# Flamingo-style block: cross-attention, expert mixture, second attention and quantised feed-forward

A Trainium2 kernel in raw Bass, and a series of changes to it. Each change is traced through the code, then its result is given.

The kernel keeps all 32 tiles of `x` in SBUF and runs four stages on them: a gated cross-attention, a mixture of experts over 8 chunks of 512 tokens, a second cross-attention and a feed-forward with scaled 8-bit operands and a squared ReLU. Each engine has its own instruction stream; `sweep` and `chunks` unroll the first and last steps and `tiles` the first two, and each puts the rest in a `Fori` loop. PE multiplies and transposes into eight PSUM banks, ACT and DVE empty the banks, Pool builds masked keys and values and the LayerNorm scale, and SP moves data. Many buffers come in pairs picked by parity. Counting semaphores order the engines: a wait for count n stands for the n-th increment of its producer, and a DMA counts 16.

## The inputs

The reference program's inputs, by name, type and shape:

~~~text
x: float32 [64, 64, 256]
ctx_512: float32 [64, 64, 64]
g_xattn: float32 [2]
g_ffn: float32 [2]
L0_ffn_gate_w: float32 [64, 256]
L0_ffn_gu_w: float32 [64, 128, 256]
L0_ffn_dp_w: float32 [64, 256, 64]
L0_ffn_sh_gate_w: float32 [64, 256]
L0_ffn_sh_up_w: float32 [64, 256]
L0_ffn_sh_down_w: float32 [256, 64]
L0_ffn_sh_gate1_w: float32 [1, 256]
L1_xattn_Wc: float32 [256, 256]
L1_xattn_bc: float32 [256]
L1_ffn_w_fc: float32 [1024, 256]
L1_ffn_w_proj: float32 [256, 1024]
~~~

## The kernel

This version passes the check below. Parts that the changes do not touch are left out, as marked.

~~~python
import numpy as np
import concourse.bass as bass
from concourse import mybir
ALU = mybir.AluOpType
ACT = mybir.ActivationFunctionType
AX = mybir.AxisListType
F32 = mybir.dt.float32
F16 = mybir.dt.float16
BF16 = mybir.dt.bfloat16
RMAX = bass.bass_isa.ReduceOp.max
P = 128
B, S, H = 64, 64, 256
C = 64
NT = B * S // P
G = 4
E, I = 64, 64
NPAIR = E // 2
CH = 512
NCH = B * S // CH
TPC = CH // P
KT = H // P
FF = 1024
NF = FF // P
PW = KT * 2 * P + H
SMW = 4 * 64
EPS = 1e-5
FP8_MAX = 448.0
GRID = float(2 ** 20)
FLOOR = 1.5 * 2.0 ** 14
LAYERS = ((8, 8), (4, 16))
def const_columns():
    at, out = 0, {}
    for name, width in (("ident", P), ("mask0", 8), ("mask1", 4), ("neg0", 8), ("neg1", 4),
                        ("vmask0", 4 * C), ("vmask1", 2 * C), ("ones0", 4 * 8), ("ones1", 2 * 4)):
        out[name] = (at, width)
        at += width
    return out, at
# ... lines 38 to 41 left out
    def put(name, block):
        a, w = cols[name]
        t[:, a:a + w] = block.reshape(P, w)
# ... lines 45 to 51 left out
        put(f"vmask{layer}", np.arange(C)[None, None, :] // d == head)
        put(f"ones{layer}", np.arange(nk)[None, None, :] == head)
    return t
def selectors():
    r = np.arange(P)[:, None] % E
    return (r == np.arange(NPAIR * P)[None, :] // I).astype(np.float16)
def known(t):
    return isinstance(t, int)
def stand_alone(eng, side):
    eng.sem_inc(side, 1)
def inside(t):
    return not known(t) or 0 <= t < NT
def past(t, n):
    return not known(t) or t >= n
def sweep(eng, step):
    for t in range(-3, 4):
        step(t, t % 2)
    with eng.Fori(4, NT - 5, 2) as t:
        step(t, 0)
        step(t + 1, 1)
    for t in range(NT - 4, NT + 1):
        step(t, t % 2)
def chunks(eng, body):
    body(0, False, True)
    with eng.Fori(1, NCH - 1) as c:
        body(c, True, True)
    body(NCH - 1, True, False)
def tiles(eng, n, body):
    body(0, 0)
    body(1, 1)
    with eng.Fori(2, n - 1, 2) as t:
        body(t, 0)
        body(t + 1, 1)
def flamingo_block(nc, x_in, ctx, ctxT, gates, consts, sel_in, wpairs, wsmall, wshdown, wc_in, bc_in, wfc_in, wproj_in, out):
    sb = lambda name, shape, dt=F32: nc.alloc_sbuf_tensor(name, shape, dt)
# ... lines 87 to 91 left out
    WH = region[:, 0:NPAIR * PW].rearrange("p (n w) -> p n w", w=PW)
    WL = region[:, NPAIR * PW:2 * NPAIR * PW].rearrange("p (n w) -> p n w", w=PW)
    V = sb("V", [P, B, C])
    KH = sb("KH", [P, B, S], F16)
    KL = sb("KL", [P, B, S], F16)
# ... lines 97 to 128 left out
    XG = [carve([G, C + W0]) for _ in range(2)]
# ... lines 130 to 133 left out
    VD = [carve([2, 4 * W0]) for _ in range(2)]
    EX = [carve([512]) for _ in range(4)]
    PVS = carve([G, P])
    RC = carve([G, 8])
    ON = [carve([H]) for _ in range(2)]
# ... lines 139 to 141 left out
    ONT = [carve([KT, P]) for _ in range(2)]
    used[0] = 0
    XN = carve([H])
    XNH, XNL = carve([KT, CH], F16), carve([KT, CH], F16)
    XCH, XCL = carve([KT, CH], F16), carve([KT, CH], F16)
    WNT, WCT = carve([CH], F16), carve([CH], F16)
    LG, MR, EXL, MK, WU = carve([E]), carve([E]), carve([E]), carve([E]), carve([E])
    WD = carve([2, E])
    V8, NV, SU, RI = carve([8]), carve([1]), carve([1]), carve([1])
    SL = [carve([CH]) for _ in range(2)]
    IN = [carve([CH]) for _ in range(2)]
    IH = [carve([CH], F16) for _ in range(3)]
    IL = [carve([CH], F16) for _ in range(3)]
    SG = carve([CH])
    DT = carve([KT, CH])
    sel = carve([NPAIR, P], F16)
    used[0] = 0
    R = [carve([CH]) for _ in range(2)]
    HS = [carve([CH]) for _ in range(2)]
    CC = [carve([2 * CH]) for _ in range(2)]
    UU = [carve([2 * CH]) for _ in range(2)]
    XD = [carve([H]) for _ in range(2)]
    YO = [carve([H]) for _ in range(2)]
    AM, AP1, HM, FS = carve([NT]), carve([4]), carve([NCH * NF]), carve([24])
    fr = region[:, :].bitcast(F32)
    XF = fr[:, 0:KT * NT * P].rearrange("p (k n) -> p k n", k=KT)
    WF = fr[:, 8192:8192 + KT * FF]
    WP = fr[:, 10240:10240 + NF * H]
# ... lines 170 to 176 left out
    bank = [nc.alloc_psum_tensor(f"bank{n}", [P, 512], F32) for n in range(8)]
    def cv(name):
        a, w = cols[name]
        return cst[:, a:a + w]
# ... lines 181 to 192 left out
    A = [{n: sem(f"{n}{layer}") for n in names} for layer in range(2)]
    KF = region[:, NPAIR * PW * 2 - 2 * B * S:].bitcast(F32)
    smf = region[:, NPAIR * PW * 2 - 2 * B * S - 2 * (KT * SMW + H):NPAIR * PW * 2 - 2 * B * S].bitcast(F32)
    STAT_BASE = [0, NT, 2 * NT, 3 * NT]
    xv = x_in.rearrange("(n p) h -> p n h", p=P)
    ov = out.rearrange("(n p) h -> p n h", p=P)
    def tile_x(t):
        return x[:, bass.ds(t, 1), :].rearrange("p a h -> p (a h)") if not known(t) else x[:, t, :]
    def attention_shape(layer):
        nk, d = LAYERS[layer]
        return nk, d, nk // 2, C + nk, G * nk * S // 512, nk // 4
# ... lines 204 to 207 left out
    M = {n: sem("m_" + n) for n in mnames}
    ST = NPAIR + 1
    fnames = ("tp_ready", "xf_ready", "am_done", "amx", "ams", "amr", "c_done", "u_done", "x8_ready", "w8_ready", "abs_ready", "hm_done", "hmx",
              "hr", "fs", "h_ready", "r_ready", "hs_ready", "hc_done", "hu_done", "h8_ready", "y_ready", "y_done", "wamx", "was")
    F = {n: sem("f_" + n) for n in fnames}
    with nc.Block() as block:
        @block.sync
        def _(sp):
            sp.dma_start(cst[:, :], consts).then_inc(d_small, 16)
            for n, g in enumerate(gates):
                sp.dma_start(gate[:, 2 * n:2 * n + 2], g.rearrange("(a d) -> a d", a=1).to_broadcast([P, 2])).then_inc(d_small, 16)
            sp.dma_start(KF[0:C, :], ctxT).then_inc(d_kt, 16)
            sp.dma_start(KF[C:P, :], ctxT).then_inc(d_kt, 16)
            sp.dma_start(x[:, 0:4, :], xv[:, 0:4, :]).then_inc(d_xa, 16)
            for half in range(2):
                sp.dma_start(V[half * S:(half + 1) * S, :, :], ctx.rearrange("b t c -> t b c")).then_inc(d_ctx, 16)
            sp.dma_start(x[:, 4:NT, :], xv[:, 4:NT, :]).then_inc(d_xb, 16)
            sp.dma_start(smf[:, 0:KT * SMW], wsmall).then_inc(d_wsm, 16)
            sp.dma_start(smf[0:I, KT * SMW:KT * SMW + H], wshdown).then_inc(d_wsm, 16)
            for n in range(2):
                sp.dma_start(stage[n], wpairs[:, n, :]).then_inc(d_w, 16)
                sp.wait_ge(d_w, 16 * (n + 1))
            with sp.Fori(2, NPAIR - 1, 2) as n:
                for j in range(2):
                    sp.wait_ge(wlo_done, n + j - 1)
                    stand_alone(sp, side_s)
                    sp.dma_start(stage[j], wpairs[:, bass.ds(n + j, 1), :].rearrange("p a w -> p (a w)")).then_inc(d_w, 16)
                    sp.wait_ge(d_w, 16 * (n + j + 1))
                    stand_alone(sp, side_s)
            sp.wait_ge(A[0]["x_done"], NT)
            sp.wait_ge(wlo_done, NPAIR)
            sp.dma_start(sel.rearrange("p n m -> p (n m)"), sel_in).then_inc(d_sel, 16)
            sp.wait_ge(M["dn_done"], NCH * ST)
            sp.dma_start(wc, wc_in).then_inc(d_late, 16)
            sp.dma_start(bc, bc_in.rearrange("(a d) -> a d", a=1).to_broadcast([P, H])).then_inc(d_late, 16)
            sp.dma_start(WF, wfc_in).then_inc(d_wf, 16)
            sp.dma_start(WP, wproj_in).then_inc(d_wp, 16)
            with sp.Fori(0, NT - 1, 2) as t:
                for j in range(2):
                    sp.wait_ge(F["y_done"], t + j + 1)
                    stand_alone(sp, side_s)
                    sp.dma_start(ov[:, bass.ds(t + j, 1), :].rearrange("p a h -> p (a h)"), YO[j]).then_inc(stored[j], 16)
            for j in range(2):
                sp.wait_ge(stored[j], 16 * (NT // 2))
        @block.gpsimd
        def _(pool):
            pool.memset(neghalf[:, :], -0.5).then_inc(half_set, 1)
            pool.memset(epsilon[:, :], EPS).then_inc(half_set, 1)
            pool.wait_ge(half_set, 2)
            def rstd(t, j, layer):
                n = STAT_BASE[layer] + t + 1
                pool.wait_ge(ln_mv, n)
                pool.tensor_tensor(ve[:, j, :], mv[:, j, 1:2], epsilon[:, :], ALU.add).then_inc(ln_ve, 1)
                pool.wait_ge(ln_ve, n)
                pool.tensor_tensor(rs[:, j, :], ve[:, j, :], neghalf[:, :], ALU.pow).then_inc(ln_rs, 1)
            def attention(layer, a):
                nk, d, npair, w, _, _ = attention_shape(layer)
                mask, neg = cv(f"mask{layer}"), cv(f"neg{layer}")
                vmask, ones = cv(f"vmask{layer}"), cv(f"ones{layer}")
                if layer == 0:
                    pool.wait_ge(d_small, 16 * 3)
                else:
                    pool.wait_ge(M["ft_done"], NT)
                for j in range(2):
                    for b in range(2):
                        pool.tensor_copy(VD[j][:, b, 0:npair * w].rearrange("p (n w) -> p n w", w=w)[:, :, C:w],
                                         ones.rearrange("p (n k) -> p n k", k=nk)).then_inc(a["vd_set"], 1)
                def step(t, j):
                    if inside(t + 3):
                        rstd(t + 3, 1 - j, 0 if layer == 0 else 2)
                    if inside(t + 2):
                        if past(t, 0):
                            pool.wait_ge(a["sc_ready"], (t + 1) * 2 * (nk // 4))
                        if layer == 0 and known(t) and t == -2:
                            pool.wait_ge(kv_ready, 2)
                            pool.wait_ge(sm_ready, 2)
                        for b in range(2):
                            for dst, keys, m in ((KD1[j], KH, mask), (KD2[j], KL, neg)):
                                pool.tensor_tensor(dst[:, b, 0:nk * S].rearrange("p (k t) -> p k t", k=nk),
                                                   keys[:, bass.ds((t + 2) * 2 + b, 1), :].to_broadcast([P, nk, S]),
                                                   m.unsqueeze(2).to_broadcast([P, nk, S]), ALU.mult).then_inc(a["kd_ready"], 1)
                        if past(t, 0):
                            pool.wait_ge(a["pv_ready"], t + 1)
                        if layer == 0 and known(t) and t == -2:
                            pool.wait_ge(d_ctx, 32)
                        for b in range(2):
                            pool.tensor_tensor(VD[j][:, b, 0:npair * w].rearrange("p (n w) -> p n w", w=w)[:, :, 0:C],
                                               V[:, bass.ds((t + 2) * 2 + b, 1), :].to_broadcast([P, npair, C]),
                                               vmask.rearrange("p (n c) -> p n c", c=C), ALU.mult).then_inc(a["vd_ready"], 1)
                    if layer == 0 and inside(t):
                        pool.wait_ge(d_w, 16 * (t + 1))
                        hi = WH[:, bass.ds(t, 1), :].rearrange("p a w -> p (a w)")
                        lo = WL[:, bass.ds(t, 1), :].rearrange("p a w -> p (a w)")
                        pool.tensor_copy(hi, stage[j]).then_inc(whi_done, 1)
                        pool.wait_ge(whi_done, t + 1)
                        pool.tensor_tensor(lo, stage[j], hi, ALU.subtract).then_inc(wlo_done, 1)
                sweep(pool, step)
            attention(0, A[0])
            def low(n, s):
                pool.wait_ge(M["ih_ready"], n)
                pool.tensor_tensor(IL[s % 3], IN[s % 2], IH[s % 3], ALU.subtract).then_inc(M["il_ready"], 1)
            for t in range(TPC):
                rstd(t, t % 2, 1)
            def chunk(c, back, ahead):
                for s in range(ST):
                    low(c * ST + s + 1, s)
                    if ahead and s % 8 == 0 and s < NPAIR:
                        i = s // 8
                        rstd((c + 1) * TPC + i, i % 2, 1)
# ... lines 317 to 323 left out
            def rounded(c, j):
                if past(c, 2):
                    pool.wait_ge(F["y_ready"], (c - 1) * TPC)
                for f in range(NF):
                    pool.wait_ge(F["hu_done"], c * NF + f + 1)
                    pool.tensor_tensor(H8[j][:, f, :], UU[f % 2][:, 0:CH], CC[f % 2][:, 0:CH], ALU.subtract).then_inc(F["h8_ready"], 1)
            tiles(pool, NCH, rounded)
        @block.scalar
        def _(act):
            act.wait_ge(d_small, 16 * 3)
            act.activation(tg[:, :], gate[:, :], ACT.Tanh).then_inc(tanh_done, 1)
            act.wait_ge(d_kt, 32)
            act.copy(KH[:, :, :].rearrange("p b t -> p (b t)"), KF).then_inc(kt_hi, 1)
            def attention(layer, a):
                nk, d, npair, w, nmx, nsc = attention_shape(layer)
                def exps(t, j, u):
                    n = t * 2 * nsc + u
                    back = 4 // (2 * nsc)
                    if past(t, back):
                        act.wait_ge(a["pv_ready"], t - back + 1)
                    act.wait_ge(a["sc_ready"], n + 1)
                    act.activation(EX[(u + (0 if nsc == 2 else 2 * j)) % 4], bank[4 + u % 2][:, :], ACT.Exp,
                                   scale=d ** -0.5).then_inc(a["ex_ready"], 1)
                def step(t, j):
                    if inside(t + 1):
                        if past(t, 1):
                            act.wait_ge(a["sc_ready"], t * 2 * nsc)
                        act.wait_ge(a["t1_ready"], t + 2)
                        act.copy(Q1[1 - j], bank[0][:, :].rearrange("p (g s) -> p g s", g=G)).then_inc(a["q_hi"], 1)
                    if inside(t):
                        for u in range(nsc):
                            exps(t, j, u)
                    if layer == 1 and inside(t - 1):
                        act.wait_ge(a["ont_ready"], t)
                        act.copy(ONT[1 - j], bank[7][:, 0:H].rearrange("p (k t) -> p k t", k=KT)).then_inc(a["onts_ready"], 1)
                    if inside(t):
                        for u in range(nsc, 2 * nsc):
                            exps(t, j, u)
                    if inside(t + 1):
                        act.wait_ge(a["t2_ready"], t + 2)
                        act.copy(Q2[1 - j][0:w], bank[1][0:w, :].rearrange("p (g s) -> p g s", g=G)).then_inc(a["q2_ready"], 1)
                    if inside(t):
                        act.wait_ge(a["pv_ready"], t + 1)
                        if past(t, 1):
                            act.wait_ge(a["ot_ready"], t)
                        act.copy(PVS[0:w].rearrange("p g (b s) -> p g b s", b=2),
                                 bank[6][0:w, :].rearrange("p (b g s) -> p g b s", b=2, g=G)).then_inc(a["pvs_ready"], 1)
                sweep(act, step)
            attention(0, A[0])
            def prep(t, i):
                cols_i = slice(i * P, (i + 1) * P)
                def turn():
                    act.wait_ge(M["tp_ready"], t + 1)
                    act.copy(XNH[:, :, cols_i], bank[7][:, 0:H].rearrange("p (k t) -> p k t", k=KT)).then_inc(M["xt_hi"], 1)
                def exp():
                    act.wait_ge(M["nv_done"], t + 1)
                    act.activation(EXL, LG, ACT.Exp, bias=NV).then_inc(M["ex_done"], 1)
                def weights():
                    act.wait_ge(M["wt_ready"], t + 1)
                    act.copy(WNT[:, cols_i], bank[7][:, 0:P]).then_inc(M["wt_hi"], 1)
                return turn, exp, weights
            act.wait_ge(A[0]["x_done"], NT)
# ... lines 386 to 388 left out
            def chunk(c, back, ahead):
                base = c * ST
                def silu(s):
                    rows = P if s < NPAIR else I
                    act.wait_ge(M["g_ready"], base + s + 1)
                    if back or s >= 2:
                        act.wait_ge(M["in_ready"], base + max(s - 1, 0))
                    act.activation(SL[s % 2][0:rows, :], bank[s % 2][0:rows, :], ACT.Silu).then_inc(M["sl_ready"], 1)
                def high(s):
                    rows = P if s < NPAIR else I
                    act.wait_ge(M["in_ready"], base + s + 1)
                    if back or s >= 3:
                        act.wait_ge(M["dn_done"], base + s - 2)
                    act.copy(IH[s % 3][0:rows, :], IN[s % 2][0:rows, :]).then_inc(M["ih_ready"], 1)
                for s in range(ST):
                    if s == NPAIR:
# ... lines 405 to 426 left out
            def keep(t, j):
                act.wait_ge(F["tp_ready"], t + 1)
                act.copy(XF[:, :, bass.ds(t * P, P)], bank[j][:, 0:H].rearrange("p (k t) -> p k t", k=KT)).then_inc(F["xf_ready"], 1)
            tiles(act, NT, keep)
            act.wait_ge(F["ams"], 4)
# ... lines 432 to 436 left out
            for src, at, width in todo:
                for m in range(width // (2 * CH)):
                    if n >= 2:
                        act.wait_ge(F["x8_ready"], n - 1)
                    act.activation(CC[n % 2], src[:, m * 2 * CH:(m + 1) * 2 * CH], ACT.Abs, scale=FS[:, at:at + 1]).then_inc(F["abs_ready"], 1)
                    n += 1
            act.wait_ge(F["fs"], 1)
            def squares(c, j):
                def square(f):
                    n = c * NF + f
                    act.wait_ge(F["r_ready"], n + 1)
                    if past(c, 1) or f >= 2:
                        act.wait_ge(F["hu_done"], n - 1)
                    act.activation(HS[f % 2], R[f % 2], ACT.Square).then_inc(F["hs_ready"], 1)
                for f in range(NF):
                    if past(c, 1) or f >= 2:
                        act.wait_ge(F["hs_ready"], c * NF + f - 1)
                    act.wait_ge(F["h_ready"], NCH * NF + c * NF + f + 1)
                    act.activation(R[f % 2], bank[f % 4][:, :], ACT.Relu, scale=FS[:, 16:17]).then_inc(F["r_ready"], 1)
                    if f:
                        square(f - 1)
                square(NF - 1)
            tiles(act, NCH, squares)
        @block.vector
        def _(dve):
            dve.wait_ge(kt_hi, 1)
            dve.tensor_tensor(KL[0:C, :, :].rearrange("p b t -> p (b t)"), KF[0:C, :], KH[0:C, :, :].rearrange("p b t -> p (b t)"),
                              ALU.subtract).then_inc(kv_ready, 1)
            dve.memset(KL[C:P, :, :].rearrange("p b t -> p (b t)"), 1.0).then_inc(kv_ready, 1)
            dve.wait_ge(d_wsm, 32)
            dve.tensor_copy(small_h[:, :, :].rearrange("p k w -> p (k w)"), smf[:, 0:KT * SMW]).then_inc(sm_hi, 1)
            dve.tensor_copy(shd_h[:, :], smf[0:I, KT * SMW:KT * SMW + H]).then_inc(sm_hi, 1)
# ... lines 469 to 471 left out
            dve.tensor_tensor(shd_l[:, :], smf[0:I, KT * SMW:KT * SMW + H], shd_h[:, :], ALU.subtract).then_inc(sm_ready, 1)
            def stats(t, j, layer):
                n = STAT_BASE[layer] + t + 1
                dve.bn_stats(st[:, j, :], tile_x(t)).then_inc(ln_stats, 1)
                dve.wait_ge(ln_stats, n)
                stand_alone(dve, side_v)
                dve.bn_aggr(mv[:, j, :], st[:, j, :]).then_inc(ln_mv, 1)
            def norm(t, j, layer, dst, src):
                dve.wait_ge(ln_rs, STAT_BASE[layer] + t + 1)
                for d in dst[:-1]:
                    dve.tensor_scalar(d, src, mv[:, j, 0:1], rs[:, j, :], ALU.subtract, ALU.mult).then_inc(ln_twice, 1)
                dve.tensor_scalar(dst[-1], src, mv[:, j, 0:1], rs[:, j, :], ALU.subtract, ALU.mult).then_inc(ln_out, 1)
            def attention(layer, a):
                nk, d, npair, w, nmx, nsc = attention_shape(layer)
                gpu = G // nmx
                ln = 0 if layer == 0 else 2
                if layer == 0:
                    dve.wait_ge(tanh_done, 1)
                else:
                    dve.wait_ge(M["ft_done"], NT)
                    dve.wait_ge(d_late, 16 * 2)
                    dve.tensor_scalar(bcg, bc, tg[:, 1:2], None, ALU.mult).then_inc(bcg_done, 1)
                    dve.wait_ge(bcg_done, 1)
                def heads(ap):
                    return ap.rearrange("p (k g d) -> p g k d", g=G, d=d)
                def maxima(t, j, u):
                    n = t * nmx + u + 1
                    dve.wait_ge(a["mx_ready"], n)
                    dve.tensor_reduce(XG[j][:, u * gpu:(u + 1) * gpu, 2 * C:C + w],
                                      bank[2 + u % 2][:, :].rearrange("p (g k t) -> p g k t", g=gpu, t=S),
                                      AX.X, ALU.max).then_inc(a["mx_done"], 1)
                def step(t, j):
                    if inside(t + 1):
                        dve.wait_ge(a["q_hi"], t + 2)
                        dve.tensor_tensor(Q1[1 - j][C:P], bank[0][C:P, :].rearrange("p (g s) -> p g s", g=G),
                                          Q1[1 - j][C:P], ALU.subtract).then_inc(a["q_ready"], 1)
                    if inside(t - 1):
                        o = bank[7][:, 0:G * w].rearrange("p (g w) -> p g w", g=G)
                        dve.wait_ge(a["ot_ready"], t)
                        dve.reciprocal(RC[:, :, 0:nk], o[:, :, C:w]).then_inc(a["rc_done"], 1)
                        dve.wait_ge(a["rc_done"], t)
                        if layer == 1 and past(t, 3):
                            dve.wait_ge(a["ont_ready"], t - 2)
                        for g in range(G):
                            dve.tensor_tensor(heads(ON[1 - j])[:, g], o[:, g, 0:C].rearrange("p (k d) -> p k d", d=d),
                                              RC[:, g, 0:nk].unsqueeze(2).to_broadcast([P, nk, d]), ALU.mult).then_inc(a["on_ready"], 1)
                    if inside(t + 1):
                        for u in range(nmx // 2):
                            maxima(t + 1, 1 - j, u)
                    if inside(t + 3):
                        if layer == 0 and known(t) and t == -3:
                            dve.wait_ge(d_xa, 16)
                        if layer == 0 and known(t) and t == 1:
                            dve.wait_ge(d_xb, 16)
                        stats(t + 3, 1 - j, ln)
                    if inside(t - 1) and layer == 0:
                        dve.wait_ge(a["on_ready"], G * t)
                        dve.scalar_tensor_tensor(tile_x(t - 1), ON[1 - j], tg[:, 0:1], tile_x(t - 1), ALU.mult, ALU.add).then_inc(a["x_done"], 1)
                    if inside(t + 1):
                        for u in range(nmx // 2, nmx):
                            maxima(t + 1, 1 - j, u)
                    if inside(t + 2):
                        if past(t, 0):
                            dve.wait_ge(a["t2_ready"], t + 1)
                        norm(t + 2, j, ln, [XG[j][:, :, r * C:(r + 1) * C].rearrange("p g (k d) -> p g k d", d=d) for r in range(2)],
                             heads(tile_x(t + 2)))
                    if inside(t - 1) and layer == 1:
                        dve.wait_ge(a["y_ready"], t)
                        dve.scalar_tensor_tensor(tile_x(t - 1), bank[7][:, 0:H], tg[:, 1:2], tile_x(t - 1), ALU.mult, ALU.add).then_inc(a["y_read"], 1)
                        dve.wait_ge(a["y_read"], t)
                        dve.tensor_tensor(tile_x(t - 1), tile_x(t - 1), bcg, ALU.add).then_inc(a["x_done"], 1)
                sweep(dve, step)
            attention(0, A[0])
            dve.wait_ge(A[0]["x_done"], NT)
            dve.wait_ge(wlo_done, NPAIR)
            def prep(t, i):
                cols_i = slice(i * P, (i + 1) * P)
                def measure():
                    stats(t, i % 2, 1)
                def normalise():
                    if past(t, 1):
                        dve.wait_ge(M["tp_ready"], t)
                    norm(t, i % 2, 1, [XN], tile_x(t))
                def turn():
                    dve.wait_ge(M["xt_hi"], t + 1)
                    dve.tensor_tensor(XNL[:, :, cols_i], bank[7][:, 0:H].rearrange("p (k t) -> p k t", k=KT),
                                      XNH[:, :, cols_i], ALU.subtract).then_inc(M["xt_ready"], 1)
                def route():
# ... lines 560 to 564 left out
                    dve.wait_ge(M["v8_done"], t + 1)
                    dve.tensor_scalar(NV, V8[:, 0:1], -1.0, None, ALU.mult).then_inc(M["nv_done"], 1)
                    dve.match_replace(MR, V8, LG, -3.0e38).then_inc(M["mr_done"], 1)
                    dve.wait_ge(M["mr_done"], t + 1)
                    dve.tensor_tensor(MK, MR, LG, ALU.not_equal).then_inc(M["mk_done"], 1)
                def weigh():
# ... lines 571 to 573 left out
                    dve.wait_ge(M["wu_done"], 3 * t + 1)
                    dve.tensor_reduce(SU, WU, AX.X, ALU.add).then_inc(M["wu_done"], 1)
                    dve.wait_ge(M["wu_done"], 3 * t + 2)
                    dve.reciprocal(RI, SU).then_inc(M["wu_done"], 1)
                    dve.wait_ge(M["wu_done"], 3 * t + 3)
                    dve.tensor_scalar(WD, WU.unsqueeze(1).to_broadcast([P, 2, E]), RI, None, ALU.mult).then_inc(M["wd_done"], 1)
                def weights():
                    dve.wait_ge(M["wt_hi"], t + 1)
                    dve.tensor_tensor(WNT[E:P, cols_i], bank[7][E:P, 0:P], WNT[E:P, cols_i], ALU.subtract).then_inc(M["wts_ready"], 1)
                return measure, normalise, turn, route, weigh, weights
            def hand_over(c):
                if not (known(c) and c == 0):
                    dve.wait_ge(M["u_ready"], c * ST)
                dve.wait_ge(M["wts_ready"], (c + 1) * TPC)
                dve.wait_ge(M["xt_ready"], (c + 1) * TPC)
                dve.tensor_copy(XCH.rearrange("p k t -> p (k t)"), XNH.rearrange("p k t -> p (k t)")).then_inc(M["turned"], 1)
                dve.tensor_copy(XCL.rearrange("p k t -> p (k t)"), XNL.rearrange("p k t -> p (k t)")).then_inc(M["turned"], 1)
                dve.tensor_copy(WCT, WNT).then_inc(M["turned"], 1)
# ... lines 592 to 595 left out
            def hand_back(t):
                dve.wait_ge(M["ft_ready"], t + 1)
                dve.tensor_tensor(tile_x(t), tile_x(t), bank[7][:, 0:H], ALU.add).then_inc(M["ft_done"], 1)
            def chunk(c, back, ahead):
                base = c * ST
# ... lines 601 to 628 left out
            for i in range(TPC):
                hand_back((NCH - 1) * TPC + i)
            attention(1, A[1])
            def biggest(dst, src):
                dve.tensor_reduce(dst, src, AX.X, ALU.max, apply_absolute_value=True).then_inc(F["am_done"], 1)
            dve.wait_ge(A[1]["x_done"], NT)
            def normalise(t, j):
                if past(t, 2):
                    dve.wait_ge(F["tp_ready"], t - 1)
                norm(t, j, 3, [XD[j]], tile_x(t))
                dve.wait_ge(ln_out, STAT_BASE[3] + t + 1)
                dve.tensor_reduce(AM[:, bass.ds(t, 1)], XD[j], AX.X, ALU.max, apply_absolute_value=True).then_inc(F["am_done"], 1)
            stats(0, 0, 3)
            stats(1, 1, 3)
            normalise(0, 0)
            stats(2, 0, 3)
            normalise(1, 1)
            stats(3, 1, 3)
            normalise(2, 0)
            with dve.Fori(3, NT - 2, 2) as t:
                stats(t + 1, 0, 3)
                normalise(t, 1)
                stats(t + 2, 1, 3)
                normalise(t + 1, 0)
            normalise(NT - 1, 1)
            dve.wait_ge(F["am_done"], NT)
            biggest(FS[:, 0:1], AM)
            dve.wait_ge(d_wf, 16)
            biggest(FS[:, 1:2], WF)
            dve.wait_ge(d_wp, 16)
            biggest(FS[:, 2:3], WP)
            dve.wait_ge(F["amx"], 1)
            dve.tensor_scalar(FS[:, 8:11], FS[:, 3:6], 1.0 / FP8_MAX, 1e-6, ALU.mult, ALU.max).then_inc(F["ams"], 1)
            dve.wait_ge(F["ams"], 1)
            dve.reciprocal(FS[:, 11:14], FS[:, 8:11]).then_inc(F["ams"], 1)
            dve.wait_ge(F["ams"], 2)
            dve.tensor_scalar(FS[:, 17:20], FS[:, 11:14], GRID, None, ALU.mult).then_inc(F["ams"], 1)
            dve.tensor_tensor(FS[:, 16:17], FS[:, 8:9], FS[:, 9:10], ALU.mult).then_inc(F["ams"], 1)
            dve.wait_ge(F["ams"], 4)
            def quantise(dst, src, inv, n):
                cc, uu = CC[n % 2], UU[n % 2]
                dve.wait_ge(F["abs_ready"], n + 1)
                dve.tensor_scalar(cc, cc, FLOOR, None, ALU.max).then_inc(F["c_done"], 1)
                dve.wait_ge(F["c_done"], n + 1)
                dve.scalar_tensor_tensor(uu, src, inv, cc, ALU.mult, ALU.add).then_inc(F["u_done"], 1)
                dve.wait_ge(F["u_done"], n + 1)
                dve.tensor_tensor(dst, uu, cc, ALU.subtract).then_inc(F["x8_ready"], 1)
# ... lines 676 to 687 left out
            def largest(c, j):
                for f in range(NF):
                    dve.wait_ge(F["h_ready"], c * NF + f + 1)
                    dve.tensor_reduce(HM[:, bass.ds(c * NF + f, 1)], bank[f % 4][:, :], AX.X, ALU.max).then_inc(F["hm_done"], 1)
            tiles(dve, NCH, largest)
            dve.wait_ge(F["hm_done"], NCH * NF)
            dve.tensor_reduce(FS[:, 6:7], HM, AX.X, ALU.max).then_inc(F["hr"], 1)
            dve.wait_ge(F["hmx"], 1)
# ... lines 696 to 703 left out
            dve.wait_ge(F["ams"], 9)
            dve.tensor_scalar(FS[:, 22:23], FS[:, 21:22], GRID, None, ALU.mult).then_inc(F["fs"], 1)
            dve.wait_ge(F["fs"], 1)
            def rounding(c, j):
                for f in range(NF):
                    n = c * NF + f
                    dve.wait_ge(F["hs_ready"], n + 1)
                    if past(c, 1) or f >= 2:
                        dve.wait_ge(F["h8_ready"], n - 1)
                    dve.tensor_scalar(CC[f % 2][:, 0:CH], HS[f % 2], FS[:, 22:23], FLOOR, ALU.mult, ALU.max).then_inc(F["hc_done"], 1)
                    dve.wait_ge(F["hc_done"], n + 1)
                    dve.scalar_tensor_tensor(UU[f % 2][:, 0:CH], HS[f % 2], FS[:, 21:22], CC[f % 2][:, 0:CH],
                                             ALU.mult, ALU.add).then_inc(F["hu_done"], 1)
                if past(c, 1):
                    finish(c - 1)
            def finish(c):
                for i in range(TPC):
                    n = c * TPC + i
                    dve.wait_ge(F["y_ready"], n + 1)
                    if past(c, 1) or i >= 2:
                        dve.wait_ge(stored[i % 2], 16 * (c * (TPC // 2) + i // 2))
                    dve.scalar_tensor_tensor(YO[i % 2], bank[4 + i % 2][:, 0:H], FS[:, 23:24], tile_x(n), ALU.mult, ALU.add).then_inc(F["y_done"], 1)
            tiles(dve, NCH, rounding)
            finish(NCH - 1)
        @block.tensor
        def _(pe):
            def attention(layer, a):
# ... lines 731 to 737 left out
                def maxima(t, j, u):
                    n = t * nmx + u
                    if past(t, 1) or u >= 2:
                        pe.wait_ge(a["mx_done"], n - 1)
                    for g in range(gpu):
                        for b in range(2):
                            mm = pe.matmul(bank[2 + u % 2][b * S:(b + 1) * S, g * nk * S:(g + 1) * nk * S],
                                           Q1[j][:, u * gpu + g, b * S:(b + 1) * S], KD1[j][:, b, 0:nk * S],
                                           start=True, stop=True)
                    mm.then_inc(a["mx_ready"], 1)
                def scores(t, j, u):
# ... lines 749 to 752 left out
                    for p in range(2):
# ... lines 754 to 756 left out
                        mm = pe.matmul(o, KD2[j][0:w, b, kc], Q2[j][0:w, :, b * S:(b + 1) * S], start=False, stop=True)
                    mm.then_inc(a["sc_ready"], 1)
                def values(t, j, b):
                    if b == 0:
                        pe.wait_ge(a["vd_ready"], 2 * t + 2)
                        if past(t, 1):
                            pe.wait_ge(a["pvs_ready"], t)
                    pe.wait_ge(a["ex_ready"], t * 2 * nsc + (b + 1) * nsc)
                    for p in range(npair):
                        e = EX[(b * nsc + p // 2 + (0 if nsc == 2 else 2 * j)) % 4]
                        mm = pe.matmul(bank[6][0:w, b * 256:(b + 1) * 256], VD[j][:, b, p * w:(p + 1) * w],
                                       e[:, (p % 2) * 256:(p % 2 + 1) * 256], start=(p == 0), stop=(p == npair - 1))
                    if b == 1:
                        mm.then_inc(a["pv_ready"], 1)
                def step(t, j):
                    if inside(t + 1):
                        pe.wait_ge(ln_out, ln + t + 2)
                        if past(t, 0):
                            pe.wait_ge(a["q_ready"], t + 1)
                        for g in range(G):
                            mm = pe.transpose(bank[0][:, g * P:(g + 1) * P],
                                              XG[1 - j][:, g, 0:2 * C], ident)
                        mm.then_inc(a["t1_ready"], 1)
                    if inside(t - 1):
                        pe.wait_ge(a["pvs_ready"], t)
                        if past(t, 2):
                            pe.wait_ge(a["on_ready"], G * (t - 1))
                            if layer == 1:
                                pe.wait_ge(a["y_read"], t - 1)
                        for g in range(G):
                            mm = pe.transpose(bank[7][:, g * w:(g + 1) * w],
                                              PVS[0:w, g, :], ident[0:w, 0:w])
                        mm.then_inc(a["ot_ready"], 1)
                    if inside(t):
                        pe.wait_ge(a["q2_ready"], t + 1)
                        for u in range(nsc):
                            scores(t, j, u)
                    if inside(t + 1):
                        pe.wait_ge(a["q_ready"], t + 2)
                        pe.wait_ge(a["kd_ready"], 4 * (t + 2))
                        for u in range(nmx // 2):
                            maxima(t + 1, 1 - j, u)
                    if inside(t - 1) and layer == 1:
                        pe.wait_ge(a["on_ready"], G * t)
                        for k in range(KT):
                            mm = pe.transpose(bank[7][:, k * P:(k + 1) * P], ON[1 - j][:, k * P:(k + 1) * P], ident)
                        mm.then_inc(a["ont_ready"], 1)
                    if inside(t):
                        for u in range(nsc, 2 * nsc):
                            scores(t, j, u)
                    if inside(t + 1):
                        for u in range(nmx // 2, nmx):
                            maxima(t + 1, 1 - j, u)
                    if inside(t):
                        values(t, j, 0)
                    if inside(t - 1) and layer == 1:
                        pe.wait_ge(a["onts_ready"], t)
                        for k in range(KT):
                            mm = pe.matmul(bank[7][:, 0:H], ONT[1 - j][:, k, :], wc[:, k, :], start=(k == 0), stop=(k == KT - 1))
                        mm.then_inc(a["y_ready"], 1)
                    if inside(t + 1):
                        pe.wait_ge(a["mx_done"], (t + 2) * nmx)
                        if past(t, 0):
                            pe.wait_ge(a["q2_ready"], t + 1)
                        for g in range(G):
                            mm = pe.transpose(bank[1][0:w, g * P:(g + 1) * P], XG[1 - j][:, g, C:C + w], ident)
                        mm.then_inc(a["t2_ready"], 1)
                    if inside(t):
                        values(t, j, 1)
# ... lines 826 to 830 left out
            def prep(t, i):
                def turn(after):
                    pe.wait_ge(ln_out, STAT_BASE[1] + t + 1)
                    after()
                    for k in range(KT):
                        mm = pe.transpose(bank[7][:, k * P:(k + 1) * P], XN[:, k * P:(k + 1) * P], ident)
                    mm.then_inc(M["tp_ready"], 1)
# ... lines 838 to 845 left out
                def weights():
                    pe.wait_ge(M["wd_done"], t + 1)
                    pe.transpose(bank[7][:, 0:P], WD.rearrange("p a e -> p (a e)"), ident).then_inc(M["wt_ready"], 1)
                return turn, logits, weights
            pe.wait_ge(A[0]["x_done"], NT)
# ... lines 851 to 853 left out
            for t in range(TPC):
                turn, logits, weights = prep(t, t)
                turn(lambda: pe.wait_ge(M["wts_ready"], t) if t else None)
                logits()
                weights()
# ... lines 859 to 861 left out
                def into(o, wh, wl, m0, rows):
                    n = 0
                    for k in range(KT):
                        for ww, xx in ((wh, XCH), (wl, XCH), (wh, XCL)):
                            mm = pe.matmul(o, ww(k), xx[:, k, :], start=(n == 0), stop=(n == 3 * KT - 1))
                            n += 1
                    return mm
# ... lines 869 to 903 left out
                def turn_back(t, i):
                    if i == 0:
                        pe.wait_ge(M["dt_ready"], KT * c)
                    for k in range(KT):
                        mm = pe.transpose(bank[7][:, k * P:(k + 1) * P], DT[:, k, i * P:(i + 1) * P], ident)
                    mm.then_inc(M["ft_ready"], 1)
# ... lines 910 to 946 left out
            def turn_x(t, j):
                pe.wait_ge(ln_out, STAT_BASE[3] + t + 1)
                if past(t, 2):
                    pe.wait_ge(F["xf_ready"], t - 1)
                for k in range(KT):
                    mm = pe.transpose(bank[j][:, k * P:(k + 1) * P], XD[j][:, k * P:(k + 1) * P], ident)
                mm.then_inc(F["tp_ready"], 1)
            tiles(pe, NT, turn_x)
            pe.wait_ge(F["x8_ready"], KT * NT * P // (2 * CH) + 4)
            def hidden(c, f, free):
                if past(c, 1) or f >= 4:
                    pe.wait_ge(free, c * NF + f - 3)
                for k in range(KT):
                    mm = pe.matmul(bank[f % 4][:, :], WF8[:, k, f * P:(f + 1) * P], X8[:, k, bass.ds(c * CH, CH)],
                                   start=(k == 0), stop=(k == KT - 1))
                mm.then_inc(F["h_ready"], 1)
            def first_pass(c, j):
                for f in range(NF):
                    hidden(c, f, F["hm_done"])
            def project(c, j):
                pe.wait_ge(F["h8_ready"], (c + 1) * NF)
                for i in range(TPC):
                    if past(c, 1) or i >= 2:
# ... lines 970 to 973 left out
            def second_pass(c, j):
                for f in range(NF):
                    hidden(c, f, F["r_ready"])
                if past(c, 1):
                    project(c - 1, 1 - j)
            tiles(pe, NCH, first_pass)
            pe.wait_ge(F["hm_done"], NCH * NF)
            tiles(pe, NCH, second_pass)
            project(NCH - 1, (NCH - 1) % 2)
def kernel(**inputs):
# ... lines 984 to 987 left out
    def by_k(w):
        return w.T.reshape(KT, P, -1).transpose(1, 0, 2)
# ... lines 990 to 1011 left out
    for name, v in arrays.items():
        v = np.ascontiguousarray(v)
        data[f"in_{name}"] = v
        args[name] = nc.dram_tensor(f"in_{name}", v.shape, mybir.dt.from_np(v.dtype), kind="ExternalInput").ap()
    out = nc.dram_tensor("out", (B * S, H), F32, kind="ExternalOutput").ap()
# ... lines 1017 to 1021 left out
~~~

## The check

Each version is built for the chip and then run in the instruction-level simulator with its race detector on. The run must end, and the outputs must be finite and agree with the reference within bounds. A version can fail by a data race (a PSUM bank conflict among them), a semaphore race, a deadlock, NaN or inf, wrong values, a read of memory that it has not written, or a refusal by the build. The simulator fills memory that was never written with NaN and refuses most reads of bytes that still belong to an earlier tile.

## Change 1, to the kernel above

~~~diff
--- before.py
+++ after.py
@@ -769,14 +769,6 @@
                     if b == 1:
                         mm.then_inc(a["pv_ready"], 1)
                 def step(t, j):
-                    if inside(t + 1):
-                        pe.wait_ge(ln_out, ln + t + 2)
-                        if past(t, 0):
-                            pe.wait_ge(a["q_ready"], t + 1)
-                        for g in range(G):
-                            mm = pe.transpose(bank[0][:, g * P:(g + 1) * P],
-                                              XG[1 - j][:, g, 0:2 * C], ident)
-                        mm.then_inc(a["t1_ready"], 1)
                     if inside(t - 1):
                         pe.wait_ge(a["pvs_ready"], t)
                         if past(t, 2):
@@ -807,6 +799,14 @@
                     if inside(t + 1):
                         for u in range(nmx // 2, nmx):
                             maxima(t + 1, 1 - j, u)
+                    if inside(t + 2):
+                        pe.wait_ge(ln_out, ln + t + 3)
+                        if past(t, -1):
+                            pe.wait_ge(a["q_ready"], t + 2)
+                        for g in range(G):
+                            mm = pe.transpose(bank[0][:, g * P:(g + 1) * P],
+                                              XG[j][:, g, 0:2 * C], ident)
+                        mm.then_inc(a["t1_ready"], 1)
                     if inside(t):
                         values(t, j, 0)
                     if inside(t - 1) and layer == 1:
~~~

On the tensor engine, the transposes of `XG` into `bank[0]` move from the head of `step`, for tile t + 1, to a place before `values(t, j, 0)`, for tile t + 2. Two things are to be checked: whether the `ln_out` and `q_ready` counts awaited there can be reached without anything PE issues later, and whether `bank[0]` is overwritten only after ACT and DVE have read tile t + 1.

DVE's `norm(t + 2, j, ln, ...)` in its step t raises `ln_out` for tile t + 2, so `ln + t + 3` is one beyond the old count. Before it DVE waits for `q_hi` t + 2, `ot_ready` t, all `mx_ready` of tile t + 1, `t2_ready` t + 1 and, in layer 1, `ont_ready` t - 2. PE issues the `t1_ready` transposes behind that `q_hi`, and `t2_ready` t + 1, in step t - 1. It issues `ot_ready` t and both halves of `maxima(t + 1, 1 - j, u)` earlier in step t. Pool's `rstd` for tile t + 2 heads its step t - 1. Nothing awaited depends on later PE work.

`q_ready` reaches t + 2 when DVE has subtracted from `bank[0][C:P]` for tile t + 1. That instruction waited for `q_hi` t + 2, raised by ACT's copy of all of `bank[0]`. Both readers are therefore finished before the overwrite. At t = -2, `past(t, -1)` is false; tile 0 has no predecessor in its attention, and in layer 1 its `ln_out` follows DVE's wait for `ft_done` of NT. `XG[j]` has the parity of t + 2, so the transposes read the buffer that `norm` filled.

Verdict: it passes the check.

Result: the version passed the check.

## Change 2, to the kernel above

~~~diff
--- before.py
+++ after.py
@@ -64,9 +64,9 @@
 def past(t, n):
     return not known(t) or t >= n
 def sweep(eng, step):
-    for t in range(-3, 4):
+    for t in range(-3, 2):
         step(t, t % 2)
-    with eng.Fori(4, NT - 5, 2) as t:
+    with eng.Fori(2, NT - 5, 2) as t:
         step(t, 0)
         step(t + 1, 1)
     for t in range(NT - 4, NT + 1):
@@ -449,8 +449,6 @@
                         act.wait_ge(F["hu_done"], n - 1)
                     act.activation(HS[f % 2], R[f % 2], ACT.Square).then_inc(F["hs_ready"], 1)
                 for f in range(NF):
-                    if past(c, 1) or f >= 2:
-                        act.wait_ge(F["hs_ready"], c * NF + f - 1)
                     act.wait_ge(F["h_ready"], NCH * NF + c * NF + f + 1)
                     act.activation(R[f % 2], bank[f % 4][:, :], ACT.Relu, scale=FS[:, 16:17]).then_inc(F["r_ready"], 1)
                     if f:
@@ -641,11 +639,7 @@
             stats(0, 0, 3)
             stats(1, 1, 3)
             normalise(0, 0)
-            stats(2, 0, 3)
-            normalise(1, 1)
-            stats(3, 1, 3)
-            normalise(2, 0)
-            with dve.Fori(3, NT - 2, 2) as t:
+            with dve.Fori(1, NT - 2, 2) as t:
                 stats(t + 1, 0, 3)
                 normalise(t, 1)
                 stats(t + 2, 1, 3)
~~~

Both the `sweep` loop and the DVE loop over `normalise` start two tiles earlier, and `squares` loses ACT's wait on `hs_ready` ahead of the `Relu`. Two things are to be checked: whether each `Relu` writes `R[f % 2]` only after the `Square` that read it, and whether every wait under `past` and `known` is right for the tiles that moved into the loops.

In `squares` ACT issues `Relu` 0, `Relu` 1, `Square` 0, `Relu` 2. `square(0)` reads `R[0]`, and the next instruction, at f = 2, writes `R[f % 2]`, again `R[0]`. Before that write stands only the wait on `h_ready`. PE's `hidden` raises it; in the second pass it waits on `r_ready`, which `Relu` raises, and for f = 2 of chunk 0 it skips even that. No wait leads from `hs_ready` to the write. The Trainium skill (ScalarE: Activation LUTs) says that back-to-back ACTIVATEs overlap, so issue order does not finish the read. `Relu` 2 can write `R[0]` while `Square` 0 is reading it, which is a data race.

The loops are not at fault. `range(-3, 2)` still unrolls steps -3, -2 and 1, where the printed `known` waits sit. At step 2 the `past(t, 3)` wait asks for `ont_ready` of 0; `normalise` at tile 1 asks for `tp_ready` of 0. Both hold at once, and the other printed `past` tests were already true for the moved tiles.

Verdict: it fails with a data race.

Result: the version failed with a data race.

~~~text
RaceCondition: Single-core race (core 0)
WRITE(arena) without proper synchronization with prior op READ(arena) which is Activation instruction #1113, but this WRITE is only synchronized with Activation instructions through #1111.
Prior Instruction I-2216 : ACT Activation wait:S[f_r_ready]>=1 out=[dt.float32@arena_set+1024:[[10752, 128], [1, 512]]] in=[dt.float32@arena_set:[[10752, 128], [1, 512]], 0, 1, 0] func=ActivationFunctionType.Square  update:S[f_hs_ready]++1
Current Instruction I-2218 : ACT Activation wait:S[f_h_ready]>=67 out=[dt.float32@arena_set:[[10752, 128], [1, 512]]] in=[dt.float32@bank2_set:[[512, 128], [1, 512]], 0, dt.float32@arena_set+7296:[[10752, 128], [1, 1]], 0] func=ActivationFunctionType.Relu  update:S[f_r_ready]++1
~~~

## Change 3, to the kernel above

~~~diff
--- before.py
+++ after.py
@@ -64,9 +64,9 @@
 def past(t, n):
     return not known(t) or t >= n
 def sweep(eng, step):
-    for t in range(-3, 4):
+    for t in range(-3, 2):
         step(t, t % 2)
-    with eng.Fori(4, NT - 5, 2) as t:
+    with eng.Fori(2, NT - 5, 2) as t:
         step(t, 0)
         step(t + 1, 1)
     for t in range(NT - 4, NT + 1):
@@ -245,19 +245,19 @@
             with sp.Fori(0, NT - 1, 2) as t:
                 for j in range(2):
                     sp.wait_ge(F["y_done"], t + j + 1)
-                    stand_alone(sp, side_s)
+                    stand_alone(sp, d_xa)
                     sp.dma_start(ov[:, bass.ds(t + j, 1), :].rearrange("p a h -> p (a h)"), YO[j]).then_inc(stored[j], 16)
             for j in range(2):
                 sp.wait_ge(stored[j], 16 * (NT // 2))
         @block.gpsimd
         def _(pool):
             pool.memset(neghalf[:, :], -0.5).then_inc(half_set, 1)
-            pool.memset(epsilon[:, :], EPS).then_inc(half_set, 1)
-            pool.wait_ge(half_set, 2)
+            pool.wait_ge(half_set, 1)
             def rstd(t, j, layer):
                 n = STAT_BASE[layer] + t + 1
                 pool.wait_ge(ln_mv, n)
-                pool.tensor_tensor(ve[:, j, :], mv[:, j, 1:2], epsilon[:, :], ALU.add).then_inc(ln_ve, 1)
+                stand_alone(pool, half_set)
+                pool.tensor_scalar(ve[:, j, :], mv[:, j, 1:2], EPS, None, ALU.add).then_inc(ln_ve, 1)
                 pool.wait_ge(ln_ve, n)
                 pool.tensor_tensor(rs[:, j, :], ve[:, j, :], neghalf[:, :], ALU.pow).then_inc(ln_rs, 1)
             def attention(layer, a):
@@ -641,11 +641,7 @@
             stats(0, 0, 3)
             stats(1, 1, 3)
             normalise(0, 0)
-            stats(2, 0, 3)
-            normalise(1, 1)
-            stats(3, 1, 3)
-            normalise(2, 0)
-            with dve.Fori(3, NT - 2, 2) as t:
+            with dve.Fori(1, NT - 2, 2) as t:
                 stats(t + 1, 0, 3)
                 normalise(t, 1)
                 stats(t + 2, 1, 3)
~~~

Two loops start two tiles earlier, `rstd` adds `EPS` as an immediate in place of the `epsilon` buffer, and stand-alone increments now go to `d_xa` and `half_set`. Two things are to be checked: whether the waits on `d_xa` and `half_set` can be met only by the `x` load and the `neghalf` memset, and whether the waits in `sweep` and `normalise` hold for the tiles moved into the loops.

The printed wait on `d_xa` is DVE's `dve.wait_ge(d_xa, 16)` at step -3 of the first attention. SP's stand-alone increments of `d_xa` come only after `y_done`, which DVE raises in `finish`, the last stage of its stream. When DVE waits, the `x` load alone can have supplied the 16. The wait on `half_set` for 1 stands in Pool's stream ahead of every `rstd`, so `stand_alone(pool, half_set)` comes after it and only the `neghalf` memset can meet it. `rstd` takes `EPS` as an immediate and no longer reads `epsilon`.

`sweep` now loops from 2 to 26 by 2, covering steps 2 to 27; 28 to 32 follow. Steps -3, -2 and 1, which the printed `known` tests name, stay unrolled. Among the printed tests only `past(t, 3)` changes: at step 2 it asks for `ont_ready` of 0, and tile 1 is layer 1's first user of `ON[1]`. The `normalise` loop at t = 1 repeats the removed order, `stats` 2, tile 1, `stats` 3, tile 2; its one added wait asks for `tp_ready` of 0.

Verdict: it passes the check.

Result: the version passed the check.

## Change 4, to the kernel above

~~~diff
--- before.py
+++ after.py
@@ -245,15 +245,13 @@
             with sp.Fori(0, NT - 1, 2) as t:
                 for j in range(2):
                     sp.wait_ge(F["y_done"], t + j + 1)
-                    stand_alone(sp, side_s)
                     sp.dma_start(ov[:, bass.ds(t + j, 1), :].rearrange("p a h -> p (a h)"), YO[j]).then_inc(stored[j], 16)
             for j in range(2):
                 sp.wait_ge(stored[j], 16 * (NT // 2))
         @block.gpsimd
         def _(pool):
             pool.memset(neghalf[:, :], -0.5).then_inc(half_set, 1)
-            pool.memset(epsilon[:, :], EPS).then_inc(half_set, 1)
-            pool.wait_ge(half_set, 2)
+            pool.wait_ge(half_set, 1)
             def rstd(t, j, layer):
                 n = STAT_BASE[layer] + t + 1
                 pool.wait_ge(ln_mv, n)
~~~

The stand-alone increment before the output DMA is removed on SP, and on Pool the memset of `epsilon` goes, with the wait on `half_set` lowered to 1. Two things are to be checked: whether the wait on `y_done` still holds back the DMA that reads `YO[j]`, and whether every buffer that `rstd` reads has been written before its first use.

`finish` on DVE writes `YO[i % 2]` for tile n and raises `y_done` to n + 1. TPC is 4, so n and i have the same parity, and SP's tile t + j reads `YO[j]` after `sp.wait_ge(F["y_done"], t + j + 1)`. The Trainium skill (DMA: Bandwidth & Descriptors) says that a semaphore wait happens on the issuing sequencer before dispatch. SP therefore issues the DMA only after the write, and the `side_s` increment between them carried no data dependence. This place holds.

Besides `ve`, which it writes itself, `rstd` reads three buffers. `mv` is covered by `ln_mv`. `neghalf` is written by the remaining memset, and `pool.wait_ge(half_set, 1)` waits for exactly that one increment. The third is `epsilon[:, :]`, still the second operand of the `ALU.add` into `ve`. Its memset was the only printed write to it. Pool's first call is `rstd(0, 0, 0)`, from step -3 of the first attention, so already the first tile adds unwritten SBUF bytes to its variance. The simulator holds such bytes as never written, and this read breaks the check.

Verdict: it reads memory that it has not written, or goes out of bounds.

Result: the version read memory that it had not written, or went out of bounds.

~~~text
RuntimeError: Attempt to read data for sbuf tensor epsilon (id: 15) accessed memory that's uninitialized
~~~

## Change 5, on top of change 3

~~~diff
--- before.py
+++ after.py
@@ -245,19 +245,19 @@
             with sp.Fori(0, NT - 1, 2) as t:
                 for j in range(2):
                     sp.wait_ge(F["y_done"], t + j + 1)
-                    stand_alone(sp, d_xa)
+                    stand_alone(sp, side_s)
                     sp.dma_start(ov[:, bass.ds(t + j, 1), :].rearrange("p a h -> p (a h)"), YO[j]).then_inc(stored[j], 16)
             for j in range(2):
                 sp.wait_ge(stored[j], 16 * (NT // 2))
         @block.gpsimd
         def _(pool):
             pool.memset(neghalf[:, :], -0.5).then_inc(half_set, 1)
-            pool.wait_ge(half_set, 1)
+            pool.memset(epsilon[:, :], EPS).then_inc(half_set, 1)
+            pool.wait_ge(half_set, 2)
             def rstd(t, j, layer):
                 n = STAT_BASE[layer] + t + 1
                 pool.wait_ge(ln_mv, n)
-                stand_alone(pool, half_set)
-                pool.tensor_scalar(ve[:, j, :], mv[:, j, 1:2], EPS, None, ALU.add).then_inc(ln_ve, 1)
+                pool.tensor_tensor(ve[:, j, :], mv[:, j, 1:2], epsilon[:, :], ALU.add).then_inc(ln_ve, 1)
                 pool.wait_ge(ln_ve, n)
                 pool.tensor_tensor(rs[:, j, :], ve[:, j, :], neghalf[:, :], ALU.pow).then_inc(ln_rs, 1)
             def attention(layer, a):
~~~

The `epsilon` memset, the `tensor_tensor` add in `rstd` and the SP increment of `side_s` are restored, while the earlier loop starts in `sweep` and `normalise` stay. Two things are to be checked: whether `half_set` reaching 2 covers both memsets before `rstd` reads `epsilon` and `neghalf`, and whether the waits in the two loops are right for the tiles no longer unrolled.

Pool issues two memsets, of `neghalf` and `epsilon`, and each raises `half_set` by 1 on its own completion. The diff takes out `stand_alone(pool, half_set)`, so in the printed code these two are the only increments. `pool.wait_ge(half_set, 2)` therefore needs both, and it stands in Pool's stream before the first `rstd`. The `ALU.add` with `epsilon` and the `ALU.pow` with `neghalf` read finished buffers. On SP, `side_s` again takes the stand-alone increment, which leaves `d_xa` to the `x` load.

The loops keep their early starts. In `sweep` the trips begin at 2, 4, up to 26, so `step(t, 0)` sees even tiles and steps 2 to 27 each occur once. The printed `past` bounds of 0, 1 and 2 are true at steps 2 and 3 in either form; the bound 3 adds only `ont_ready` of at least 0. DVE's wait for `d_xb` is at step 1, which is unrolled. In `normalise`, tile 1 gains a wait for `tp_ready` of 0, and tile 2 waits for 1, which frees `XD[0]` from PE's transposes of tile 0.

Verdict: it passes the check.

Result: the version passed the check.
